# A change to a kernel

A Trainium2 kernel in raw Bass. Each change is traced through the code before it is run; then its result is given, and at the end why.

## The inputs

From the reference program:

~~~python
kernel_name = 'mk_seq_postln_d1_jaxref_r8_cdbf9e'
_drawn_inputs = setup_inputs
def setup_inputs(seed: int=0):
    np.random.seed(seed)
    _w = jnp.asarray
    def _L0_attn_setup():
        import jax, jax.numpy as jnp
        import numpy as np
        N_HEADS = 16
        HEAD_DIM = 64
        DIM = 128
        BATCH = 2
        SEQ = 256
        key = jax.random.key(seed)
        ks = jax.random.split(key, 6)
        hd = N_HEADS * HEAD_DIM
        scale_in = 1.0 / np.sqrt(DIM)
        scale_out = 1.0 / np.sqrt(hd)
        return {'x': jax.random.normal(ks[0], (BATCH, SEQ, DIM), dtype=jnp.float32), 'Wq': jax.random.normal(ks[1], (DIM, hd), dtype=jnp.float32) * scale_in, 'Wk': jax.random.normal(ks[2], (DIM, hd), dtype=jnp.float32) * scale_in, 'Wv': jax.random.normal(ks[3], (DIM, hd), dtype=jnp.float32) * scale_in, 'Wo': jax.random.normal(ks[4], (hd, DIM), dtype=jnp.float32) * scale_out, 'bo': jnp.zeros((DIM,), dtype=jnp.float32)}
    _L0_attn_in = _L0_attn_setup()
    def _L0_ffn_setup():
        import jax, jax.numpy as jnp
        import numpy as np
        TOP_K = 2
        key = jax.random.key(seed)
        k1, k2, k3, k4 = jax.random.split(key, 4)
        B, S, H, F, E = (2, 256, 128, 352, 8)
        hidden_states = jax.random.normal(k1, (B, S, H), dtype=jnp.float32)
        wqkv = jax.random.normal(k2, (3 * E, H), dtype=jnp.float32) * 0.02
        w1 = jax.random.normal(k3, (E, 2 * F, H), dtype=jnp.float32) * 0.02
        w2 = jax.random.normal(k4, (E, H, F), dtype=jnp.float32) * 0.02
        return {'hidden_states': hidden_states, 'wqkv': wqkv, 'w1': w1, 'w2': w2}
    _L0_ffn_in = _L0_ffn_setup()
    _d = {'L0_attn_x': _L0_attn_in['x'], 'L0_attn_Wq': _L0_attn_in['Wq'], 'L0_attn_Wk': _L0_attn_in['Wk'], 'L0_attn_Wv': _L0_attn_in['Wv'], 'L0_attn_Wo': _L0_attn_in['Wo'], 'L0_attn_bo': _L0_attn_in['bo'], 'L0_ffn_wqkv': _L0_ffn_in['wqkv'], 'L0_ffn_w1': _L0_ffn_in['w1'], 'L0_ffn_w2': _L0_ffn_in['w2']}
    _x0 = _d['L0_attn_x']
    _d['L0_attn_x'] = jax.random.normal(jax.random.fold_in(jax.random.key(seed), 1), (2, 1024, 128), dtype=_x0.dtype)
    del _x0
    return _d
def setup_inputs(seed=0):
    import zlib
    import numpy as np
    out = dict(_drawn_inputs(seed))
    spreads = {'L0_attn_bo': (0.0, 0.1)}
    factors = {'L0_ffn_wqkv': 8.0, 'L0_ffn_w1': 8.0, 'L0_ffn_w2': 8.0}
    for name, (base, spread) in spreads.items():
        noise = np.random.default_rng([zlib.crc32(name.encode()), seed]).standard_normal(out[name].shape)
        drawn = base * np.exp(spread * noise) if base else spread * noise
        out[name] = jnp.asarray(drawn.astype(out[name].dtype))
    for name, factor in factors.items():
        out[name] = (out[name] * factor).astype(out[name].dtype)
    return out
~~~

## The kernel

This version passes the check below. Parts that the changes do not touch are left out, as marked.

~~~python
from contextlib import ExitStack
import concourse.bass as bass
from concourse import mybir
ALU = mybir.AluOpType
ACT = mybir.ActivationFunctionType
AX = mybir.AxisListType
F32 = mybir.dt.float32
F32R = mybir.dt.float32r
F16 = mybir.dt.float16
I32 = mybir.dt.int32
P = 128
B, S, D = 2, 1024, 128
H, HD = 16, 64
E, F = 8, 352
T = B * S // P
TB = S // P
PAIRS = B * H // 2
VW = 2 * HD + 1
EPS = 1e-5
SCALE = HD ** -0.5
EXP_BIAS = 4.0
V_TOP = 32768.0
QK_TOP = 4096.0
XW_TOP = 16384.0
MAX_UNIT = 32768.0
QK_UNIT = QK_TOP / (D * XW_TOP * XW_TOP)
V_UNIT = V_TOP / (D * XW_TOP * XW_TOP)
CH = 8
PCH = 2 * CH
HALF = PAIRS // 2
LEAD_S = 3
LEAD_M = 14
PRO_MISC = 9
PRO_V = T
assert LEAD_M + 2 == PRO_V
JOBS = {0: ("values", 0), 1: ("maxima", 1), 2: ("project", 0), 4: ("project", 1), 6: ("project", 2), 8: ("project", 3),
        10: ("maxima", 0), 11: ("turn", 0), 12: ("add", 0), 13: ("turn", 1), 14: ("add", 1), 15: ("values", 1)}
FRONT_JOBS = {(9, 15): ("turnx", 0), (10, 9): ("turnx", 1), (10, 15): ("mix", 0), (11, 0): ("mix", 1), (13, 0): ("rank", 0)}
FRONT_WORK = (("vector", 9, 0, "statistics", 0), ("vector", 9, 0, "statistics", 1), ("vector", 9, 1, "statistics", 2),
# ... lines 40 to 55 left out
SEND_AT = {(14, 2): 0, (14, 6): 1, (14, 10): 2, (14, 14): 3, **{(15, n - 3): n for n in range(4, 2 * TB)}}
LAST_LOW = PCH * (PAIRS - 1) + 2
HIGH_W1_AT = {(14, 1): 0, (14, 4): 1, (14, 6): 2, (14, 9): 3, (14, 11): 4, (14, 14): 5, (15, 13): 6, (15, 14): 7}
LOW_W1_AT = {(15, 5): 0, (15, 6): 1, (15, 7): 2, (15, 9): 3, (15, 10): 4, (15, 11): 5, (15, 14): 6, (15, 15): 7}
LATE_WORK = {0: (("values", 0),), 1: (("sums", 1), ("ratio", 0), ("best", 0), ("margin", 0)),
# ... lines 61 to 64 left out
LATE_RANK = 6
LATE_LOGITS = 3
LATE_SEND = 8
FRONT_SCALAR = {(11, 10): "products", (12, 5): "logits"}
PIECES = ((0, 3), (3, 6), (6, 8))
PAD = 4
NBB = T + E - 1
ROW = D + 2
WORK = 6 * H * HD + 2 * T * P + 4 * S
NOWHERE = 1 << 20
F_CHUNKS = [(0, 128), (128, 128), (256, 96)]
def jobs_of(pp):
    def has(kind, k):
        if kind == "project":
            return pp + 2 < PAIRS
        if kind == "maxima":
            return k == 1 or pp + 1 < PAIRS
        if kind == "values":
            return pp < HALF
        return pp > 0
# ... lines 85 to 88 left out
def first_job(pp):
    return PRO_MISC + sum(len(jobs_of(i)) for i in range(pp))
def front_job(kind, k):
    for (pair, slot), job in FRONT_JOBS.items():
        if job == (kind, k):
            return first_job(pair) + jobs_of(pair)[slot][2]
def projected(pp):
    return first_job(pp) + 1 + max(number for kind, _, number in jobs_of(pp).values() if kind == "project")
def spreads(a, pairs):
    return 96 * pairs - (64 if a == 0 else 0)
def value_tile(j):
    batch, j = divmod(j, 2 * TB)
    h, i = divmod(j, TB)
    return batch * TB + i, h
class Front:
    def __init__(self, nc, ctx, y, v, work):
        sb = lambda name, shape, dt: ctx.enter_context(nc.sbuf_tensor(name, shape, dt))
        sem = lambda name: ctx.enter_context(nc.semaphore(name))
# ... lines 107 to 130 left out
        self.before = sb("before", [P, P], F32)
# ... lines 132 to 154 left out
    def then(self, engine, name, ins):
        self.steps[name] += 1
        ins.then_inc(self.s_chain[name], 1)
        engine.wait_ge(self.s_chain[name], self.steps[name])
    def number(self, kind, k):
        return [work[3:] for work in FRONT_WORK].index((kind, k))
    def parts_before(self, b, name, number):
        if b == 1:
            return number - self.number("multiply", 0)
        return sum(work[0] == name for work in FRONT_WORK[:number])
    def wait_before(self, engine, b, number):
        for name, done in self.s_part[b].items():
            before = self.parts_before(b, name, number)
            if before:
                engine.wait_ge(done, before)
    def wait_part(self, engine, b, kind, k):
        number = self.number(kind, k)
        name = FRONT_WORK[number][0] if b == 0 else "vector"
        engine.wait_ge(self.s_part[b][name], self.parts_before(b, name, number + 1))
FRONT_CONSTANTS = 9
# ... lines 175 to 200 left out
def row_ids(nc, f, b, done):
    for k in range(2):
        nc.gpsimd.iota(f.rows[b][:, k, :, D:D + 1].rearrange("p t c -> p (t c)").bitcast(I32), pattern=[[2 * P, TB]],
                       base=2 * S * b + k, channel_multiplier=2).then_inc(done, 1)
HALF_ONE = 0x5F3759DF
REFINED = 3
def root_of(nc, unit, then, f, tiles, step):
    variance, root, square = f.mv[:, tiles, 1], f.rstd[:, tiles], f.square[:, tiles]
    if step == 0:
        return unit.tensor_scalar(root.bitcast(I32), square.bitcast(I32), -1.0, float(HALF_ONE), ALU.mult, ALU.add)
    then(unit.tensor_tensor(square, root, root, ALU.mult))
    then(unit.tensor_tensor(square, square, variance, ALU.mult))
    then(unit.tensor_scalar(square, square, -0.5, 1.5, ALU.mult, ALU.add))
    return unit.tensor_tensor(root, root, square, ALU.mult)
def halve_of(nc, f, tiles):
    return nc.vector.tensor_scalar(f.square[:, tiles].bitcast(I32), f.mv[:].bitcast(I32)[:, tiles, 1], 1, None,
                                   ALU.logical_shift_right)
def shift_of(nc, unit, then, f, tiles):
    then(unit.tensor_tensor(f.shift[:, tiles], f.mv[:, tiles, 0], f.rstd[:, tiles], ALU.mult))
    return unit.tensor_scalar(f.shift[:, tiles], f.shift[:, tiles], -1.0, None, ALU.mult)
def statistics_of(nc, f, tiles):
    for t in tiles:
        ins = nc.vector.bn_stats(f.stats[:, t, :], f.y[:, t, :])
    return ins
def spread_of(nc, f, tiles):
    for t in tiles:
        ins = nc.vector.bn_aggr(f.mv[:, t, :], f.stats[:, t, :])
    return ins
def front_part(nc, engine, name, f, b, kind, k):
    unit = nc.gpsimd if name == "pool" else nc.vector
    then = lambda ins: f.then(engine, name, ins)
    tiles = slice(b * TB, (b + 1) * TB)
# ... lines 233 to 236 left out
    both = lambda x: x.unsqueeze(1).broadcast_to([P, 2, TB, E])
    ranks = f.rank[:].unsqueeze(1).broadcast_to([P, TB, E])
    g, one, hot, prod = f.g, f.one, f.hot, f.prod
    def compared(out, left, right, op):
        if name == "vector":
            return unit.tensor_tensor(out, left, right, op)
        then(unit.tensor_tensor(out, left, right, ALU.subtract))
        return unit.tensor_scalar(out, out, 0.0, None, op)
# ... lines 245 to 267 left out
        slot, half = divmod(k, 2)
# ... lines 269 to 353 left out
def front_at(nc, engine, name, f, pp, s):
    for on, pair, step, kind, k in FRONT_WORK:
        if (on, pair, step) == (name, pp, s):
            front_part(nc, engine, name, f, 0, kind, k)
def send_row(nc, f, io, b, n):
    t, slot = divmod(n, 2)
    nc.gpsimd.indirect_dma_start(
        io["sorted"][:, :], bass.IndirectOffsetOnAxis(f.where_i[:, b, slot, t:t + 1], 0),
        f.rows[b][:, slot, t, :], None).then_inc(f.s_sent[b], 16)
def front_mix(nc, f, out, tiles):
    for i in tiles:
        mm = nc.tensor.matmul(out[:, i * 3 * E:(i + 1) * 3 * E], f.x1T[:, i * P:(i + 1) * P], f.wg[:], start=True, stop=True)
    return mm
def front_rank(nc, f, out):
    nc.tensor.matmul(out[:, 0:TB * E], f.before[:], f.chosen[:, PAD:, :].rearrange("p t e -> p (t e)"),
                     start=True, stop=False)
    nc.tensor.matmul(out[:, 0:TB * E], f.ones[:], f.cum[:, 0, PAD - 1:PAD + TB - 1, :].rearrange("p t e -> p (t e)"),
                     start=False, stop=True)
    return nc.tensor.matmul(out[:, TB * E:TB * E + E], f.ones[:], f.cum[:, 0, PAD + TB - 1, :], start=True, stop=True)
def front_exp(nc, act, f, b, kind):
    f.wait_part(act, b, "subtract" if kind == "products" else "margin", 0)
    part = f.prod if kind == "products" else f.g[:, 4]
    nc.scalar.activation(part, part, ACT.Exp).then_inc(f.s_gexp, 1)
def attention(nc, io, mem):
    f = mem["front"]
    with ExitStack() as ctx:
        sb = lambda name, shape, dt: ctx.enter_context(nc.sbuf_tensor(name, shape, dt))
        sem = lambda name: ctx.enter_context(nc.semaphore(name))
# ... lines 382 to 409 left out
        aoT = sb("aoT", [P, 4, P], F32)
        sps = ctx.enter_context(nc.psum_tensor("sps", [P, 2, 1024], F32))
        mps = ctx.enter_context(nc.psum_tensor("mps", [P, 1024], F32))
        pair_bank = ctx.enter_context(nc.psum_tensor("pair_bank", [P, 2, 512], F32))
        ops, misc = pair_bank[:, 0, :], pair_bank[:, 1, :]
        early_mps = [mps[:], pair_bank[:].rearrange("p n c -> p (n c)")]
        O = ops[:, 0:4 * (HD + 1)].rearrange("p (q c) -> p q c", c=HD + 1)
# ... lines 417 to 438 left out
        s_whi, s_wlo, s_xhi, s_xlo = sem("s_whi"), sem("s_wlo"), sem("s_xhi"), sem("s_xlo")
# ... lines 440 to 444 left out
            def spread_head(par, a, hi=hi, lo=lo):
                r = slice(HD * a, HD * a + HD)
                for dst, src in ((q_hh[0:HD, par, a, :], hi[r, 0, :]), (q_hh[HD:P, par, a, :], hi[r, 0, :]),
                                 (q_lm[0:HD, par, a, :], lo[r, 0, :]), (k_hl[0:HD, par, a, :], hi[r, 1, :]),
                                 (k_hl[HD:P, par, a, :], lo[r, 1, :]), (k_h1[0:HD, par, a, :], hi[r, 1, :])):
                    sp.dma_start(dst, src).then_inc(s_head[a], 16)
# ... lines 451 to 494 left out
        def _(pe):
            def scores(pp, a, c, n):
# ... lines 497 to 505 left out
                for kt in range(2):
# ... lines 507 to 509 left out
                    mm = nc.tensor.matmul(out, k_h1[0:HD + 1, par, a, k], q_lm[0:HD + 1, par, a, q],
                                          start=False, stop=True)
                mm.then_inc(s_scores, 1)
            def maxima(item):
                pp, i = divmod(item, PCH)
# ... lines 515 to 526 left out
                for kh in range(2):
                    mm = nc.tensor.matmul(out[:, kh * 512:(kh + 1) * 512], q_hh[:, par, a, qt * P:(qt + 1) * P],
                                          k_hl[:, par, a, kh * 512:(kh + 1) * 512], start=True, stop=True)
                mm.then_inc(s_maxmm, 1)
            def three_products(out, a, b):
                a_hi, a_lo = a
                b_hi, b_lo = b
                nc.tensor.matmul(out, a_hi, b_hi, start=True, stop=False)
                nc.tensor.matmul(out, a_hi, b_lo, start=False, stop=False)
                return nc.tensor.matmul(out, a_lo, b_hi, start=False, stop=True)
            def values_of(j, out):
                t, h = value_tile(j)
                x, w = slice(t * P, (t + 1) * P), slice(h * 512, (h + 1) * 512)
                return three_products(out, (xT_hi[:, x], xT_lo[:, x]), (w_hi[:, 2, w], w_lo[:, 2, w]))
            def early_values(j):
                if j >= 4:
                    pe.wait_ge(s_v32, j - 3)
                else:
                    pe.wait_ge(s_used, 5 + j)
                values_of(j, sps[:, j // 2 % 2, j % 2 * 512:(j % 2 + 1) * 512]).then_inc(s_vps, 1)
            def project(pp, k, out):
                batch, it = divmod(pp, HALF)
                x = slice(batch * S + k % 2 * 512, batch * S + k % 2 * 512 + 512)
                w = slice(it * P, (it + 1) * P)
                return three_products(out, (w_hi[:, k // 2, w], w_lo[:, k // 2, w]), (xT_hi[:, x], xT_lo[:, x]))
            def turn_maxima(a, job, items):
                pe.wait_ge(s_mx, items)
                pe.wait_ge(s_used, job)
                nc.tensor.transpose(misc[0:TB, 0:P], mx[:, a, :], mem["ident"][:]).then_inc(s_misc, 1)
            def turn_output(par, half, job, units):
                pe.wait_ge(s_oevac, units)
                pe.wait_ge(s_used, job)
                for q in range(4):
                    mm = nc.tensor.transpose(misc[:, q * P:(q + 1) * P], mem["ao"][:, par, 4 * half + q, :],
                                             mem["ident"][:])
                mm.then_inc(s_misc, 1)
            def turn_tokens(half, job):
                f.wait_part(pe, 0, "apply", 2 * half + 1)
                pe.wait_ge(s_used, job)
                for q in range(4):
                    mm = nc.tensor.transpose(misc[:, q * P:(q + 1) * P], mem["y"][:, 4 * half + q, :], mem["ident"][:])
                mm.then_inc(s_misc, 1)
            def project_output(par, job, loads):
                pe.wait_ge(s_wo, loads)
                pe.wait_ge(s_used, job)
                for q in range(4):
                    mm = nc.tensor.matmul(misc[:, q * P:(q + 1) * P], aoT[:, q, :], mem["wo"][:, par, :],
                                          start=True, stop=True)
                mm.then_inc(s_misc, 1)
            def values(pp, a, c, n):
                batch, it = divmod(pp, HALF)
# ... lines 578 to 587 left out
                for kt in range(2):
                    vt = v[:, batch * TB + 2 * kk + kt, 2 * it + a, :]
                    for q in range(4):
# ... lines 591 to 595 left out
                        mm = nc.tensor.matmul(O[:, q, :], pl[:, buf, w], vt[:, 0:HD + 1], start=False,
                                              stop=(kk == CH // 2 - 1 and kt == 1 and q == 3), skip_group_check=True)
                mm.then_inc(s_pv, 1)
            pe.wait_ge(s_ident, 1)
            pe.wait_ge(s_top, 4)
            nc.tensor.transpose(misc[0:4, 0:P], tops[:], mem["ident"][:]).then_inc(s_topT, 1)
            pe.wait_ge(s_high, 2)
            pe.wait_ge(s_four, 1)
            nc.tensor.matmul(ops[:, 0:4], ones4[:], spread_tops[:], start=True, stop=True).then_inc(s_alltop, 1)
            pe.wait_ge(s_xhi, 1)
            pe.wait_ge(s_xlo, 1)
            for k in range(4):
                if k % 2 == 0:
# ... lines 609 to 627 left out
            for n in range(LEAD_S):
                pe.wait_ge(s_v32, PRO_V - 2 if n == 0 else PRO_V)
                scores(0, 0, n, n)
            pe.wait_ge(s_xlo, 2)
            value = PRO_V
            for pp in range(PAIRS):
# ... lines 634 to 671 left out
        def _(act):
            def exps(n):
                act.wait_ge(s_scores, n + 1)
                nc.scalar.activation(p32[:, n % 4, :], sps[:, n % 2, :], ACT.Exp, bias=EXP_BIAS, scale=escale[:, 0:1])
                nc.scalar.activation(ph[:, n % 4, :], sps[:, n % 2, :], ACT.Exp, bias=EXP_BIAS,
                                     scale=escale[:, 0:1]).then_inc(s_exp, 1)
            def send_max(par, a, jobs, sent):
                act.wait_ge(s_used, jobs)
                if sent:
                    act.wait_ge(s_negm, sent)
                act.dma_start(q_lm[HD:HD + 1, par, a, :], negm[:, a, :]).then_inc(s_negm, 16)
            def round_piece(k, job, pairs, src=misc[:], hi=hi):
                if pairs and k == 0:
                    for a in range(2):
                        act.wait_ge(s_head[a], spreads(a, pairs))
                act.wait_ge(s_misc, job + 1)
                nc.scalar.activation(hi[:, k // 2, k % 2 * 512:(k % 2 + 1) * 512], src, ACT.Copy,
                                     scale=QK_UNIT).then_inc(s_hi, 1)
            def take_turned(job):
                act.wait_ge(s_misc, job + 1)
                nc.scalar.activation(aoT[:].rearrange("p q t -> p (q t)"), misc[:], ACT.Copy,
                                     scale=vinv[:, 0:1]).then_inc(s_used, 1)
            def value_rows(j):
                t, h = value_tile(j)
                return v[:, t, h * H // 2:(h + 1) * H // 2, 0:HD]
            def early_high_values(j):
                act.wait_ge(s_vps, j + 1)
                if j >= 4:
                    act.wait_ge(s_vlo, j - 3)
                src = sps[:, j // 2 % 2, j % 2 * 512:(j % 2 + 1) * 512]
                nc.scalar.activation(value_rows(j), src.rearrange("p (h c) -> p h c", c=HD), ACT.Copy,
                                     scale=V_UNIT).then_inc(s_vhi, 1)
                nc.scalar.activation(v32[:, j % 4, :], src, ACT.Copy, scale=V_UNIT).then_inc(s_v32, 1)
            def high_values(j, job):
                act.wait_ge(s_misc, job + 1)
                nc.scalar.activation(value_rows(j), misc[:].rearrange("p (h c) -> p h c", c=HD), ACT.Copy,
                                     scale=V_UNIT).then_inc(s_vhi, 1)
            def high_weights(k):
                nc.scalar.activation(w_hi[:, k, :], w_raw[k], ACT.Copy, scale=scales[:, k + 1:k + 2]).then_inc(s_whi, 1)
            act.wait_ge(s_bound, 2)
            nc.scalar.activation(xT_hi[:, 0:S], xT[:, 0:S], ACT.Copy, scale=scales[:, 0:1]).then_inc(s_xhi, 1)
            high_weights(0)
            high_weights(1)
# ... lines 715 to 720 left out
            for k in range(4):
                round_piece(k, 4 + k, 0, p1_banks[k], hi1)
            nc.scalar.activation(xT_hi[:, S:], xT[:, S:], ACT.Copy, scale=scales[:, 0:1]).then_inc(s_xhi, 1)
            for t in range(PRO_V):
                early_high_values(t)
                if t == TB + 2:
                    send_max(0, 0, PRO_MISC, None)
            for a in range(2):
                act.wait_ge(s_head[a], spreads(a, 2))
            act.wait_ge(s_xlo, 2)
            act.wait_ge(s_scaled, 2)
            for n in range(LEAD_S):
# ... lines 733 to 736 left out
            for pp in range(PAIRS):
                par = pp % 2
                jobs, job = jobs_of(pp), first_job(pp)
                for s in range(PCH):
# ... lines 741 to 753 left out
                    if (pp, s) in HIGH_W1_AT:
                        e = HIGH_W1_AT[pp, s]
                        act.wait_ge(f.s_w1, 16 * E)
                        for a in range(2):
                            act.wait_ge(s_head[a], spreads(a, PAIRS))
                        nc.scalar.copy(f.w1_hi[:, e, :], f.w1[:, e, :]).then_inc(f.s_w1hi, 1)
                    front_at(nc, act, "scalar", f, pp, s)
                    if (pp, s) in FRONT_SCALAR:
# ... lines 762 to 764 left out
        def _(pool):
            def low_parts(n):
                pool.wait_ge(s_exp, n + 1)
                nc.gpsimd.tensor_tensor(pl[:, n % 4, :], p32[:, n % 4, :], ph[:, n % 4, :],
                                        ALU.subtract).then_inc(s_subp, 1)
            nc.gpsimd.memset(mem["ident"][:], 0.0).then_inc(s_zero, 1)
            pool.wait_ge(s_zero, 1)
            nc.gpsimd.affine_select(out=mem["ident"][:], in_=mem["ident"][:], compare_op=ALU.not_equal, fill=1.0,
# ... lines 773 to 782 left out
            def early_low_values(j):
                t, h = value_tile(j)
                rows = v[:, t, h * H // 2:(h + 1) * H // 2, :]
                pool.wait_ge(s_v32, j + 1)
                nc.gpsimd.tensor_tensor(rows[:, :, HD + 1:VW], v32[:, j % 4, :].rearrange("p (h c) -> p h c", c=HD),
                                        rows[:, :, 0:HD], ALU.subtract).then_inc(s_vlo, 1)
            pool.wait_ge(s_bound, 2)
            pool.wait_ge(s_w[2], 16)
            nc.gpsimd.tensor_scalar(w32[:], w_raw[2], scales[:, 3:4], None, ALU.mult).then_inc(s_wv32, 1)
            pool.wait_ge(s_whi, 3)
            pool.wait_ge(s_wv32, 1)
            nc.gpsimd.tensor_tensor(w_lo[:, 2, :], w32[:], w_hi[:, 2, :], ALU.subtract).then_inc(s_wvlo, 1)
            pool.wait_ge(s_x, 16)
            pool.wait_ge(s_bo, 16)
# ... lines 797 to 818 left out
        def _(dve):
            def reduce_max(item):
                pp, i = divmod(item, PCH)
                dve.wait_ge(s_maxmm, item + 1)
                src = early_mps[item % 2] if item < LEAD_M else mps[:]
                nc.vector.tensor_reduce(mx[:, i // TB, i % TB:i % TB + 1], src, AX.X, ALU.max).then_inc(s_mx, 1)
            def last_low_parts(n):
                dve.wait_ge(s_exp, n + 1)
                nc.vector.tensor_tensor(pl[:, n % 4, :], p32[:, n % 4, :], ph[:, n % 4, :],
                                        ALU.subtract).then_inc(s_subv, 1)
            def low_values(j):
                t, h = value_tile(j)
                rows = v[:, t, h * H // 2:(h + 1) * H // 2, :]
                dve.wait_ge(s_vhi, j + 1)
                nc.vector.scalar_tensor_tensor(
                    out=rows[:, :, HD + 1:VW], in0=misc[:].rearrange("p (h c) -> p h c", c=HD), scalar=V_UNIT,
                    in1=rows[:, :, 0:HD], op0=ALU.mult, op1=ALU.subtract)\
                    .then_inc(s_used, 1)
            def rest_of_piece(k, pieces, src=misc[:], hi=hi, lo=lo):
                dve.wait_ge(s_hi, pieces)
                cols = slice(k % 2 * 512, (k % 2 + 1) * 512)
                nc.vector.scalar_tensor_tensor(out=lo[:, k // 2, cols], in0=src, scalar=QK_UNIT,
                                               in1=hi[:, k // 2, cols], op0=ALU.mult,
                                               op1=ALU.subtract).then_inc(s_used, 1)
            def negate_maxima(a, job, sent):
                if sent is not None:
                    dve.wait_ge(s_negm, sent)
                dve.wait_ge(s_misc, job + 1)
                nc.vector.tensor_scalar(negm[:, a, :], misc[0:TB, 0:P], -1.0 / MAX_UNIT, None,
                                        ALU.mult).then_inc(s_used, 1)
            def add_output(pp, half, job):
                dve.wait_ge(s_misc, job + 1)
                tiles = slice(pp // HALF * TB + 4 * half, pp // HALF * TB + 4 * half + 4)
                y = mem["y"][:, tiles, :]
                nc.vector.tensor_tensor(y, misc[:].rearrange("p (q d) -> p q d", q=4), y, ALU.add).then_inc(s_used, 1)
            def normalise(par, a, half, unit):
                dve.wait_ge(s_pv, 4 * unit + 4)
                nc.vector.reciprocal(rec[:], O[:, :, HD]).then_inc(s_rec, 1)
                dve.wait_ge(s_rec, unit + 1)
                nc.vector.tensor_tensor(mem["ao"][:, par, 4 * half:4 * half + 4, a * HD:(a + 1) * HD], O[:, :, 0:HD],
                                        rec[:].unsqueeze(2).broadcast_to([P, 4, HD]),
                                        ALU.mult).then_inc(s_oevac, 1)
            def take_front(kind, half, job):
                dve.wait_ge(s_misc, job + 1)
                if kind == "turnx":
                    nc.vector.tensor_copy(f.x1T[:, 512 * half:512 * half + 512], misc[:]).then_inc(s_used, 1)
                if kind == "mix":
                    nc.vector.tensor_copy(f.mixed[:, 4 * half:4 * half + 4, :].rearrange("p t c -> p (t c)"),
                                          misc[:, half * 12 * E:(half + 1) * 12 * E]).then_inc(s_used, 1)
                if kind == "rank":
                    nc.vector.tensor_copy(f.ranked[:], misc[:, 0:TB * E + E]).then_inc(s_used, 1)
                dve.wait_ge(s_used, job + 1)
            def low_inputs(batch):
                x = slice(batch * S, (batch + 1) * S)
                dve.wait_ge(s_xhi, batch + 1)
                nc.vector.scalar_tensor_tensor(out=xT_lo[:, x], in0=xT[:, x], scalar=scales[:, 0:1], in1=xT_hi[:, x],
                                               op0=ALU.mult, op1=ALU.subtract).then_inc(s_xlo, 1)
            def low_weights(k):
                dve.wait_ge(s_whi, k + 1)
                nc.vector.scalar_tensor_tensor(out=w_lo[:, k, :], in0=w_raw[k], scalar=scales[:, k + 1:k + 2],
                                               in1=w_hi[:, k, :], op0=ALU.mult, op1=ALU.subtract).then_inc(s_wlo, 1)
            nc.vector.memset(v[:, :, :, HD:HD + 1].rearrange("p t h o -> p (t h) o"), 1.0).then_inc(s_ones, 1)
            for column, loaded, part in ((1, s_w[0], w_raw[0]), (0, s_xT, xT), (2, s_w[1], w_raw[1]), (3, s_w[2], w_raw[2])):
# ... lines 882 to 890 left out
            nc.vector.tensor_scalar(spread_tops[:], mem["ident"][0:4, 0:4], highest[:, 0:1], None,
                                    ALU.mult).then_inc(s_high, 1)
# ... lines 893 to 918 left out
            for pp in range(PAIRS):
                par = pp % 2
                jobs, job = jobs_of(pp), first_job(pp)
                for s in range(PCH):
# ... lines 923 to 949 left out
                    if (pp, s) in LOW_W1_AT:
                        e = LOW_W1_AT[pp, s]
                        dve.wait_ge(f.s_w1hi, e + 1)
                        nc.vector.tensor_tensor(f.w1_lo[:, e, :], f.w1[:, e, :], f.w1_hi[:, e, :],
                                                ALU.subtract).then_inc(f.s_w1lo, 1)
                    front_at(nc, dve, "vector", f, pp, s)
                late = jobs.get(PCH - 1, (None, 0, 0))
                late = (late[0], late[1], late[2] - len(jobs))
                normalise(par, 1, 1, 4 * pp + 3)
def mixture(nc, io, mem):
    f = mem["front"]
    YB = 16
    FINAL = NBB + 8
    PARTS = 8 + REFINED
    with ExitStack() as ctx:
        sb = lambda name, shape, dt: ctx.enter_context(nc.sbuf_tensor(name, shape, dt))
        sem = lambda name: ctx.enter_context(nc.semaphore(name))
        y = mem["y"]
        f.rows.append(sb("rows1", [P, 2, TB, ROW], F32))
        aoT = mem["flat"][:, T * H * VW - 2048:].bitcast(F32).rearrange("p (h c) -> p h c", h=2)
# ... lines 970 to 972 left out
        xb = sb("xb", [P, NBB, ROW], F32)
        x_hi = sb("x_hi", [P, 2, P], F32R)
        x_lo = sb("x_lo", [P, 2, P], F32R)
        silu = sb("silu", [P, 2, F], F32)
        he = sb("he", [P, 2, F], F32)
        heT = sb("heT", [P, 2, 3 * P], F32)
        yb = free[:, 2 * T * D:2 * T * D + YB * D].rearrange("p (n d) -> p n d", n=YB)
        back = free[:, 0:2 * T * D].rearrange("p (t s d) -> p t s d", t=T, s=2)
        bank = ctx.enter_context(nc.psum_tensor("bank", [P, 8, 512], F32))
        tps = bank[:, 6:8, :]
        mps = bank[:, 2, 0:TB * 3 * E]
        a_of = lambda i: bank[:, 0 if i % 2 == 0 else 6, 0:F]
        g_of = lambda i: bank[:, 1 if i % 2 == 0 else 7, 0:F]
        x_of = lambda i: bank[:, 2 + i % 2, 0:P]
        heT_bank, y_bank, rank_bank = bank[:, 4, 0:3 * P], bank[:, 5, 0:D], bank[:, 5, 2 * D:2 * D + TB * E + E]
        s_ao, s_aoT, s_wout = sem("s_ao"), sem("s_aoT"), sem("s_wout")
        s_w2 = sem("s_w2")
        s_turn, s_taken, s_mixmm, s_mixed = sem("s_turn"), sem("s_taken"), sem("s_mixmm"), sem("s_mixed")
        s_rank, s_ranked, s_ids = sem("s_rank"), sem("s_ranked"), sem("s_ids1")
        s_spread, s_root, s_shifted, s_rows1 = sem("s_spread"), sem("s_root"), sem("s_shifted"), sem("s_rows1")
        s_normed = [sem("s_normed_act"), sem("s_normed_dve")]
        s_xb = [sem(f"s_xb{k}") for k in range(NBB)]
        s_gone = [sem(f"s_gone{k}") for k in range(NBB)]
        s_back = [sem(f"s_back{k}") for k in range(T // 4)]
        s_xt, s_xhi, s_xlo, s_h, s_silu = (sem(n) for n in ("s_xt", "s_xhi", "s_xlo", "s_h", "s_silu"))
# ... lines 998 to 1002 left out
        def _(sp):
            def fetch_second_weights():
                for c, (off, n) in enumerate(F_CHUNKS):
                    sp.dma_start(w2[0:n, :, c, :], io["w2T"][:, off:off + n, :].rearrange(
                        "e p h -> p e h")).then_inc(s_w2, 16)
            def fetch_block(i):
                sp.dma_start(xb[:, i % NBB, :], io["sorted"][i * P:(i + 1) * P, :]).then_inc(s_xb[i % NBB], 16)
            def fetch_home(k):
                sp.dma_start(back[:, 4 * k:4 * k + 4], io["home"][4 * k * 2 * P:(4 * k + 4) * 2 * P, :].rearrange(
                    "(t p s) d -> p t s d", p=P, s=2)).then_inc(s_back[k], 16)
            out = io["out"].rearrange("b (t p) d -> p (b t) d", p=P)
            def store(k):
                sp.wait_ge(s_final, min(4 * k + 4, T - 2))
                if k == 3:
                    sp.wait_ge(s_final_dve, 1)
                sp.dma_start(out[:, 4 * k:4 * k + 4, :], y[:, 4 * k:4 * k + 4, :]).then_inc(s_out, 16)
# ... lines 1019 to 1039 left out
        def _(pe):
            for half in range(2):
                for q in range(4):
                    tr = nc.tensor.transpose(bank[:, half, q * P:(q + 1) * P], mem["ao"][:, 1, 4 * half + q, :],
                                             mem["ident"][:])
                tr.then_inc(s_ao, 1)
            for half in range(2):
                pe.wait_ge(s_aoT, half + 1)
                for q in range(4):
                    mm = nc.tensor.matmul(bank[:, 3 + half, q * D:(q + 1) * D], aoT[:, half, q * P:(q + 1) * P],
                                          mem["wo"][:, 1, :], start=True, stop=True)
                mm.then_inc(s_wout, 1)
            for half in range(2):
                pe.wait_ge(s_normed[half], 1)
                for q in range(4):
                    tr = nc.tensor.transpose(tps[:, half, q * P:(q + 1) * P], y[:, TB + 4 * half + q, :], mem["ident"][:])
                tr.then_inc(s_turn, 1)
            pe.wait_ge(f.s_wg, 16)
            for half in range(2):
                pe.wait_ge(s_taken, half + 1)
                mm = front_mix(nc, f, mps, range(4 * half, 4 * half + 4))
            mm.then_inc(s_mixmm, 1)
            def turn_block(i):
                pe.wait_ge(s_xb[i % NBB], 16 * (i // NBB) + 16)
                if i >= 2:
                    pe.wait_ge(s_xlo, i - 1)
                nc.tensor.transpose(x_of(i), xb[:, i % NBB, 0:D], mem["ident"][:]).then_inc(s_xt, 1)
            def hidden(i, owner_of):
                pe.wait_ge(s_xlo, i + 1)
                if i >= 2:
                    pe.wait_ge(s_he, i - 1)
                for out, o in ((a_of(i), 0), (g_of(i), F)):
                    w_hi = w1_hi[:, bass.ds(owner_of, 1), o:o + F].rearrange("p e f -> p (e f)")
                    w_lo = w1_lo[:, bass.ds(owner_of, 1), o:o + F].rearrange("p e f -> p (e f)")
                    nc.tensor.matmul(out, x_hi[:, i % 2, :], w_hi, start=True, stop=False)
                    nc.tensor.matmul(out, x_hi[:, i % 2, :], w_lo, start=False, stop=False)
                    mm = nc.tensor.matmul(out, x_lo[:, i % 2, :], w_hi, start=False, stop=True)
                mm.then_inc(s_h, 1)
            def turn_hidden(i):
                pe.wait_ge(s_he, i + 1)
                if i >= 1:
                    pe.wait_ge(s_heT, i)
                for c, (off, n) in enumerate(F_CHUNKS):
                    tr = nc.tensor.transpose(heT_bank[0:n, c * P:(c + 1) * P], he[:, i % 2, off:off + n], mem["ident"][:])
                tr.then_inc(s_het, 1)
            def down(i, owner_of):
                if i >= 1:
                    pe.wait_ge(s_yb, i)
                if i == LATE_RANK:
                    f.wait_part(pe, 1, "count", 0)
                    front_rank(nc, f, rank_bank).then_inc(s_rank, 1)
                pe.wait_ge(s_heT, i + 1)
                if i == LATE_RANK:
                    pe.wait_ge(s_ranked, 1)
                for c, (off, n) in enumerate(F_CHUNKS):
                    w = w2[0:n, bass.ds(owner_of, 1), c, :].rearrange("p e d -> p (e d)")
                    mm = nc.tensor.matmul(y_bank, heT[0:n, i % 2, c * P:(c + 1) * P], w, start=(c == 0),
                                          stop=(c == len(F_CHUNKS) - 1))
                mm.then_inc(s_ymm, 1)
            f.wait_part(pe, 0, "owner", 1)
            pe.wait_ge(s_mixed, 1)
            turn_block(0)
            turn_block(1)
            pe.wait_ge(f.s_w1lo, E)
            pe.wait_ge(s_w2, 16 * len(F_CHUNKS))
            owners = {}
            for i in range(B * NBB + 2):
                if i == NBB:
                    f.wait_part(pe, 1, "owner", 1)
                if i < B * NBB:
                    owners[i] = pe.value_load(f.owner_i[0:1, i:i + 1], min_val=0, max_val=E - 1)
                    hidden(i, owners[i])
# ... lines 1112 to 1114 left out
                    turn_hidden(i - 1)
                if i >= 2:
                    down(i - 2, owners[i - 2])
        @block.scalar
        def _(act):
            for half in range(2):
                act.wait_ge(s_ao, half + 1)
                nc.scalar.activation(aoT[:, half, :], bank[:, half, :], ACT.Copy,
                                     scale=mem["vinv"][:, 0:1]).then_inc(s_aoT, 1)
            act.wait_ge(s_spread, 1)
            nc.scalar.activation(f.rstd[:, TB:], f.mv[:, TB:, 1], ACT.Sqrt, bias=EPS).then_inc(s_root, 1)
            act.wait_ge(s_shifted, 1)
            for t in range(TB, TB + 4):
                ins = nc.scalar.activation(y[:, t, :], y[:, t, :], ACT.Identity, bias=f.shift[:, t:t + 1],
                                           scale=f.rstd[:, t:t + 1])
            ins.then_inc(s_normed[0], 1)
            for half in range(2):
                act.wait_ge(s_turn, half + 1)
                nc.scalar.copy(f.x1T[:, half * 512:(half + 1) * 512], tps[:, half, :]).then_inc(s_taken, 1)
            act.wait_ge(s_mixmm, 1)
            nc.scalar.copy(f.mixed[:].rearrange("p t c -> p (t c)"), mps).then_inc(s_mixed, 1)
            front_exp(nc, act, f, 1, "products")
            def take_block(i):
                act.wait_ge(s_xt, i + 1)
                if i >= 2:
                    act.wait_ge(s_h, i - 1)
                nc.scalar.copy(x_hi[:, i % 2, :], x_of(i)).then_inc(s_xhi, 1)
            def silus(i):
                act.wait_ge(s_h, i + 1)
                if i >= 2:
                    act.wait_ge(s_he, i - 1)
                nc.scalar.activation(silu[:, i % 2, :], a_of(i), ACT.Silu).then_inc(s_silu, 1)
            def take_hidden(i):
                act.wait_ge(s_het, i + 1)
                if i >= 2:
                    act.wait_ge(s_ymm, i - 1)
                nc.scalar.copy(heT[:, i % 2, 0:2 * P], heT_bank[:, 0:2 * P])
                nc.scalar.copy(heT[0:F - 2 * P, i % 2, 2 * P:], heT_bank[0:F - 2 * P, 2 * P:]).then_inc(s_heT, 1)
            def weigh(i):
                act.wait_ge(s_ymm, i + 1)
                if i >= YB:
                    act.wait_ge(s_gone[(i - YB) % NBB], 16 * ((i - YB) // NBB + 1))
                nc.scalar.activation(yb[:, i % YB, :], y_bank, ACT.Copy,
                                     scale=xb[:, i % NBB, D + 1:D + 2]).then_inc(s_yb, 1)
            def apply_norm(t):
                act.wait_ge(s_ready, 1)
                nc.scalar.activation(y[:, t, :], y[:, t, :], ACT.Identity, bias=f.shift[:, t:t + 1],
                                     scale=f.rstd[:, t:t + 1]).then_inc(s_final, 1)
            take_block(0)
            take_block(1)
            for i in range(B * NBB + 2):
                if i < B * NBB:
                    silus(i)
                if i + 2 < B * NBB:
                    take_block(i + 2)
                if 1 <= i < B * NBB + 1:
                    take_hidden(i - 1)
                if i >= 2:
                    weigh(i - 2)
# ... lines 1174 to 1195 left out
            def send_rows():
                pool.wait_ge(s_ids, 2)
                pool.wait_ge(s_rows1, 4)
                f.wait_part(pool, 1, "weight", 0)
                f.wait_part(pool, 1, "where", 1)
                for n in range(2 * TB):
                    send_row(nc, f, io, 1, n)
# ... lines 1203 to 1205 left out
                pool.wait_ge(s_yb, i + 1)
                nc.gpsimd.indirect_dma_start(
                    io["home"][:, :], bass.IndirectOffsetOnAxis(xb[:, i % NBB, D:D + 1].bitcast(I32), 0),
                    yb[:, i % YB, :], None, bounds_check=2 * T * P - 1, oob_is_err=False).then_inc(s_gone[i % NBB], 16)
        @block.vector
        def _(dve):
            def add_output(half):
                tiles = slice(TB + 4 * half, TB + 4 * half + 4)
                dve.wait_ge(s_wout, half + 1)
                f.then(dve, "vector", nc.vector.tensor_tensor(y[:, tiles, :], bank[:, 3 + half, :].rearrange(
                    "p (q d) -> p q d", q=4), y[:, tiles, :], ALU.add))
            then = lambda ins: f.then(dve, "vector", ins)
            part = lambda kind, k=0: front_part(nc, dve, "vector", f, 1, kind, k)
            def factors(tiles, n):
                dve.wait_ge(s_root, n)
                then(nc.vector.reciprocal(f.rstd[:, tiles], f.rstd[:, tiles]))
                then(nc.vector.scalar_tensor_tensor(out=f.shift[:, tiles], in0=f.mv[:, tiles, 0], scalar=-1.0,
                                                    in1=f.rstd[:, tiles], op0=ALU.mult, op1=ALU.mult))
            def apply_here(tiles):
                for t in tiles:
                    ins = nc.vector.tensor_scalar(y[:, t, :], y[:, t, :], f.rstd[:, t:t + 1], f.shift[:, t:t + 1],
                                                  ALU.mult, ALU.add)
                return ins
            add_output(0)
            then(statistics_of(nc, f, range(TB, TB + 4)))
            add_output(1)
            then(statistics_of(nc, f, range(TB + 4, T)))
            spread_of(nc, f, range(TB, T)).then_inc(s_spread, 1)
            factors(slice(TB, T), 1)
            nc.vector.tensor_copy(f.square[:, 0:1], f.shift[:, TB:TB + 1]).then_inc(s_shifted, 1)
            apply_here(range(TB + 4, T)).then_inc(s_normed[1], 1)
            dve.wait_ge(s_mixed, 1)
            part("multiply")
            part("top")
            part("subtract")
            def take_ranks():
                dve.wait_ge(s_rank, 1)
                nc.vector.tensor_copy(f.ranked[:], rank_bank).then_inc(s_ranked, 1)
                dve.wait_ge(s_ranked, 1)
            def split_block(i):
                dve.wait_ge(s_xhi, i + 1)
                nc.vector.tensor_tensor(x_lo[:, i % 2, :], x_of(i), x_hi[:, i % 2, :], ALU.subtract).then_inc(s_xlo, 1)
            def gated(i):
                dve.wait_ge(s_silu, i + 1)
                if i >= 2:
                    dve.wait_ge(s_het, i - 1)
                nc.vector.tensor_tensor(he[:, i % 2, :], silu[:, i % 2, :], g_of(i), ALU.mult).then_inc(s_he, 1)
            def final_part(b, step):
                if step < 4:
                    k, slot = 2 * b + step // 2, step % 2
                    group = slice(4 * k, 4 * k + 4)
# ... lines 1257 to 1262 left out
                    then(spread_of(nc, f, range(b * TB, (b + 1) * TB)))
                if step >= 7:
                    if step == 7:
                        then(nc.vector.tensor_scalar(f.mv[:, b * TB:(b + 1) * TB, 1], f.mv[:, b * TB:(b + 1) * TB, 1],
                                                     EPS, None, ALU.add))
                        then(halve_of(nc, f, slice(b * TB, (b + 1) * TB)))
                    then(root_of(nc, nc.vector, then, f, slice(b * TB, (b + 1) * TB), step - 7))
                if step == PARTS - 1:
                    shift_of(nc, nc.vector, then, f, slice(b * TB, (b + 1) * TB)).then_inc(s_ready, 1)
            split_block(0)
            split_block(1)
            part("sums", 0)
            part("invert")
            for i in range(B * NBB):
                gated(i)
                if i + 2 < B * NBB:
                    split_block(i + 2)
                for kind, k in LATE_WORK.get(i, ()):
                    if (kind, k) == ("over", 0):
                        take_ranks()
# ... lines 1283 to 1296 left out
def bass_transformer_layer_moe(nc, x, xT, Wq, Wk, Wv, Wo, bo, wqkvT, w1T, w2T, out):
    io = dict(x=x, xT=xT, Wq=Wq, Wk=Wk, Wv=Wv, Wo=Wo, bo=bo, wqkvT=wqkvT, w1T=w1T, w2T=w2T, out=out)
    io["sorted"] = nc.dram_tensor("sorted", [B * NBB * P, ROW], F32, kind="Internal").ap()
    io["home"] = nc.dram_tensor("home", [2 * T * P, D], F32, kind="Internal").ap()
    with ExitStack() as ctx:
        sb = lambda name, shape, dt: ctx.enter_context(nc.sbuf_tensor(name, shape, dt))
        mem = {
            "pad": sb("pad", [P, ROW], F32),
            "s_padded": ctx.enter_context(nc.semaphore("s_padded")),
            "ident": sb("ident", [P, P], F32),
# ... lines 1307 to 1312 left out
            "s_ids": ctx.enter_context(nc.semaphore("s_ids")),
# ... lines 1314 to 1318 left out
def kernel(L0_attn_x, L0_attn_Wq, L0_attn_Wk, L0_attn_Wv, L0_attn_Wo, L0_attn_bo, L0_ffn_wqkv, L0_ffn_w1, L0_ffn_w2):
# ... lines 1320 to 1333 left out
    for name, a in ins.items():
        a = np.ascontiguousarray(a)
        arrays[f"in_{name}"] = a
        args.append(nc.dram_tensor(f"in_{name}", a.shape, mybir.dt.from_np(a.dtype), kind="ExternalInput").ap())
    args.append(nc.dram_tensor("out_0", (B, S, D), F32, kind="ExternalOutput").ap())
# ... lines 1339 to 1342 left out
~~~

## The check

Each version is built for the chip and then run in the instruction-level simulator with its race detector on. The run must end, and the outputs must be finite and agree with the reference within bounds. A version can fail by a data race, a semaphore race, a deadlock, NaN or inf, wrong values, a read of memory that it has not written, or a refusal by the build. The simulator fills memory that was never written with NaN and refuses most reads of bytes that still belong to an earlier tile.

## Change 1, to the kernel above

~~~diff
--- before.py
+++ after.py
@@ -980,7 +980,7 @@
         back = free[:, 0:2 * T * D].rearrange("p (t s d) -> p t s d", t=T, s=2)
         bank = ctx.enter_context(nc.psum_tensor("bank", [P, 8, 512], F32))
         tps = bank[:, 6:8, :]
-        mps = bank[:, 2, 0:TB * 3 * E]
+        mps = bank[:, 4, 0:TB * 3 * E]
         a_of = lambda i: bank[:, 0 if i % 2 == 0 else 6, 0:F]
         g_of = lambda i: bank[:, 1 if i % 2 == 0 else 7, 0:F]
         x_of = lambda i: bank[:, 2 + i % 2, 0:P]
@@ -1049,6 +1049,13 @@
                     mm = nc.tensor.matmul(bank[:, 3 + half, q * D:(q + 1) * D], aoT[:, half, q * P:(q + 1) * P],
                                           mem["wo"][:, 1, :], start=True, stop=True)
                 mm.then_inc(s_wout, 1)
+            def turn_block(i):
+                pe.wait_ge(s_xb[i % NBB], 16 * (i // NBB) + 16)
+                if i >= 2:
+                    pe.wait_ge(s_xlo, i - 1)
+                nc.tensor.transpose(x_of(i), xb[:, i % NBB, 0:D], mem["ident"][:]).then_inc(s_xt, 1)
+            turn_block(0)
+            turn_block(1)
             for half in range(2):
                 pe.wait_ge(s_normed[half], 1)
                 for q in range(4):
@@ -1059,11 +1066,6 @@
                 pe.wait_ge(s_taken, half + 1)
                 mm = front_mix(nc, f, mps, range(4 * half, 4 * half + 4))
             mm.then_inc(s_mixmm, 1)
-            def turn_block(i):
-                pe.wait_ge(s_xb[i % NBB], 16 * (i // NBB) + 16)
-                if i >= 2:
-                    pe.wait_ge(s_xlo, i - 1)
-                nc.tensor.transpose(x_of(i), xb[:, i % NBB, 0:D], mem["ident"][:]).then_inc(s_xt, 1)
             def hidden(i, owner_of):
                 pe.wait_ge(s_xlo, i + 1)
                 if i >= 2:
@@ -1079,6 +1081,8 @@
                 pe.wait_ge(s_he, i + 1)
                 if i >= 1:
                     pe.wait_ge(s_heT, i)
+                else:
+                    pe.wait_ge(s_mixed, 1)
                 for c, (off, n) in enumerate(F_CHUNKS):
                     tr = nc.tensor.transpose(heT_bank[0:n, c * P:(c + 1) * P], he[:, i % 2, off:off + n], mem["ident"][:])
                 tr.then_inc(s_het, 1)
@@ -1097,9 +1101,6 @@
                                           stop=(c == len(F_CHUNKS) - 1))
                 mm.then_inc(s_ymm, 1)
             f.wait_part(pe, 0, "owner", 1)
-            pe.wait_ge(s_mixed, 1)
-            turn_block(0)
-            turn_block(1)
             pe.wait_ge(f.s_w1lo, E)
             pe.wait_ge(s_w2, 16 * len(F_CHUNKS))
             owners = {}
@@ -1121,6 +1122,13 @@
                 act.wait_ge(s_ao, half + 1)
                 nc.scalar.activation(aoT[:, half, :], bank[:, half, :], ACT.Copy,
                                      scale=mem["vinv"][:, 0:1]).then_inc(s_aoT, 1)
+            def take_block(i):
+                act.wait_ge(s_xt, i + 1)
+                if i >= 2:
+                    act.wait_ge(s_h, i - 1)
+                nc.scalar.copy(x_hi[:, i % 2, :], x_of(i)).then_inc(s_xhi, 1)
+            take_block(0)
+            take_block(1)
             act.wait_ge(s_spread, 1)
             nc.scalar.activation(f.rstd[:, TB:], f.mv[:, TB:, 1], ACT.Sqrt, bias=EPS).then_inc(s_root, 1)
             act.wait_ge(s_shifted, 1)
@@ -1134,11 +1142,6 @@
             act.wait_ge(s_mixmm, 1)
             nc.scalar.copy(f.mixed[:].rearrange("p t c -> p (t c)"), mps).then_inc(s_mixed, 1)
             front_exp(nc, act, f, 1, "products")
-            def take_block(i):
-                act.wait_ge(s_xt, i + 1)
-                if i >= 2:
-                    act.wait_ge(s_h, i - 1)
-                nc.scalar.copy(x_hi[:, i % 2, :], x_of(i)).then_inc(s_xhi, 1)
             def silus(i):
                 act.wait_ge(s_h, i + 1)
                 if i >= 2:
@@ -1160,8 +1163,6 @@
                 act.wait_ge(s_ready, 1)
                 nc.scalar.activation(y[:, t, :], y[:, t, :], ACT.Identity, bias=f.shift[:, t:t + 1],
                                      scale=f.rstd[:, t:t + 1]).then_inc(s_final, 1)
-            take_block(0)
-            take_block(1)
             for i in range(B * NBB + 2):
                 if i < B * NBB:
                     silus(i)
@@ -1231,6 +1232,11 @@
             add_output(1)
             then(statistics_of(nc, f, range(TB + 4, T)))
             spread_of(nc, f, range(TB, T)).then_inc(s_spread, 1)
+            def split_block(i):
+                dve.wait_ge(s_xhi, i + 1)
+                nc.vector.tensor_tensor(x_lo[:, i % 2, :], x_of(i), x_hi[:, i % 2, :], ALU.subtract).then_inc(s_xlo, 1)
+            split_block(0)
+            split_block(1)
             factors(slice(TB, T), 1)
             nc.vector.tensor_copy(f.square[:, 0:1], f.shift[:, TB:TB + 1]).then_inc(s_shifted, 1)
             apply_here(range(TB + 4, T)).then_inc(s_normed[1], 1)
@@ -1242,9 +1248,6 @@
                 dve.wait_ge(s_rank, 1)
                 nc.vector.tensor_copy(f.ranked[:], rank_bank).then_inc(s_ranked, 1)
                 dve.wait_ge(s_ranked, 1)
-            def split_block(i):
-                dve.wait_ge(s_xhi, i + 1)
-                nc.vector.tensor_tensor(x_lo[:, i % 2, :], x_of(i), x_hi[:, i % 2, :], ALU.subtract).then_inc(s_xlo, 1)
             def gated(i):
                 dve.wait_ge(s_silu, i + 1)
                 if i >= 2:
@@ -1269,8 +1272,6 @@
                     then(root_of(nc, nc.vector, then, f, slice(b * TB, (b + 1) * TB), step - 7))
                 if step == PARTS - 1:
                     shift_of(nc, nc.vector, then, f, slice(b * TB, (b + 1) * TB)).then_inc(s_ready, 1)
-            split_block(0)
-            split_block(1)
             part("sums", 0)
             part("invert")
             for i in range(B * NBB):
~~~

### Trace

1. Hunks in order.
 - `mps` moves from bank 2 to bank 4, columns 0:192.
 - PE: `turn_block` is defined after the `s_wout` matmuls, and `turn_block(0)`, `turn_block(1)` run there. They read `xb`, write banks 2 and 3, and raise `s_xt`.
 - PE: the old definition goes.
 - PE: `turn_hidden(0)` gains `pe.wait_ge(s_mixed, 1)`.
 - PE: the old `wait_ge(s_mixed, 1)` and both old calls go.
 - ACT: `take_block(0)`, `take_block(1)` move ahead of the Sqrt (banks 2 and 3, `x_hi`, `s_xhi`); the old definition and calls go.
 - DVE: `split_block(0)`, `split_block(1)` move to after `s_spread` (banks 2 and 3, `x_lo`, `s_xlo`); the old ones go.

2. `mps` in bank 4. The earlier user is `bank[:, 3 + half, ...]` at half=1, 512 columns, read by `add_output(1)`. Can `front_mix` overwrite it too early? PE waits `s_taken` 1, which ACT raises after `s_turn` 1, after `s_normed[0]`, after `s_shifted`. DVE raises `s_shifted` after `add_output(1)`, whose `f.then` waits for its completion. The read is finished, so this reuse closes.

3. The later user of bank 4 is `heT_bank`. `turn_hidden(0)` now waits `s_mixed` 1, raised by ACT's copy out of `mps`. Later trips such as i=20 follow it on PE. No overlap remains there.

4. The removed `s_mixed` wait also stood before `hidden(0)`, `hidden(1)`. `a_of(0)`, `g_of(0)` are banks 0 and 1, read by ACT into `aoT`; PE waited `s_aoT` 2. `a_of(1)`, `g_of(1)` are banks 6 and 7, the `tps` banks; PE waits `s_taken` 2 before the second `front_mix`. Both are ordered without `s_mixed`.

5. Does the new order make a cycle? PE `turn_block(0)` waits `s_xb[0] >= 16`, `turn_block(1)` waits `s_xb[1] >= 16`. ACT waits `s_xt` 1 and 2, DVE waits `s_xhi` 1 and 2. DVE raises `s_spread` before its splits, ACT takes it after its takes. Then `s_root`, `s_shifted`, `s_normed`, and only then PE's `s_turn`. That chain is acyclic provided the fetches do not need a later event. The SP issue sequence is left out, as are the mixture's first pool lines, so that proviso is unseen.

6. `turn_block(0)` writes bank 2, columns 0:128. Within this block nothing printed uses bank 2 before it: transposes used 0 and 1, the output matmuls 3 and 4. `mps` has left it. The first write is clear.

7. `turn_block(1)` writes `x_of(1) = bank[:, 3, 0:128]`. Who last used bank 3? The half=0 output matmuls wrote `bank[:, 3, 0:512]` and raised `s_wout` to 1. DVE reads it in `add_output(0)`: `dve.wait_ge(s_wout, half + 1)`, then a `tensor_tensor` over all of `bank[:, 3, :]`. What tells PE this read is done? After `s_wout` 1, PE's waits are `s_aoT` 2 (raised by ACT from banks 0 and 1), `s_xb[0]` 16 and `s_xb[1]` 16. For i<2 the `s_xlo` wait is skipped. None of them comes from DVE's read.

8. Could `s_xb[1]` carry that order? It is raised by `fetch_block(1)`, a read of `sorted` rows 128:256 into `xb[:, 1, :]`. Those rows concern batch 0, sent by `SEND_AT` during attention pairs 14 and 15, before this block. `add_output(0)` works on `y[:, 8:12]` of batch 1, which the fetch does not touch. A wait on it could exist only in the unseen SP lines, and the data flow asks for none.

9. In the former order `turn_block(1)` came after `s_normed[half]` and `s_mixed`, both past `add_output(0)`; the move takes that cover away. The Trainium skill's PSUM page says a TensorE write and a VectorE read in one bank and quadrant at the same time raise `PSUM_COLLISION`. Here even the columns 0:128 overlap. If the transpose lands first, `y` for tile 8 takes a token block instead of the projection.

10. Remaining moves. `x_hi[:, 0:2]`, `x_lo[:, 0:2]` are written before any `hidden`; `hidden(0)` waits `s_xlo` 1, `hidden(1)` waits 2. `turn_block(2)` waits `s_xlo` 1, and for it ACT's `take_block(2)` waits `s_h` 1. `split_block(1)` reads bank 3 after `add_output(0)` in DVE order with the `f.then` wait. The last trip, block 29, uses `s_xlo` 28, unchanged. Counts hold; operands keep their engines and memories.

11. Weighing: the printed waits leave PE's transpose into bank 3 unordered against DVE's read in `add_output(0)`. That is a missing order on every schedule as a race detector sees it, and it comes before any wrong value is compared. Deadlock has no printed support. The forecast is a data race on PSUM bank 3, with the unseen SP waits as the only doubt.

Verdict before the run: it fails with a data race (chance of passing: 10 in 100).

### Result

The version failed with a data race.

~~~text
PsumBankConflict: PSUM bank conflict (core 0): DVE READ(bank) and the earlier PE WRITE(bank) both use PSUM bank 3, partitions 0-31, and nothing orders them: the earlier instruction is PE instruction #8279 and engine DVE is only synchronized with PE instructions through #8273.
Prior Instruction I-13304 :  PE Matmult wait:S[s_xb1]>=16 out=[dt.float32@bank_set+1536:[[4096, 128], [1, 128]]] in=[dt.float32@ident_set:[[128, 128], [1, 128]], dt.float32@xb_set+130:[[2990, 128], [1, 128]]] start_tensor_calc=True stop_tensor_calc=True is_transpose=True tile_size=(128, 128) tile_position=(0, 0)  update:S[s_xt]++1
Current Instruction I-17148 : DVE TensorTensor wait:S[s_wout]>=1 out=[dt.float32@y_set+1024:[[2048, 128], [1, 512]]] in=[dt.float32@bank_set+1536:[[4096, 128], [1, 512]], dt.float32@y_set+1024:[[2048, 128], [1, 512]]] op=AluOpType.add  update:S[s_vector_chain]++1
~~~

## Trying a fix

Step 7 found this fault. PE I-13304, waiting `s_xb1` 16, is the moved `turn_block(1)`; DVE I-17148, waiting `s_wout` 1, is `add_output(0)`, both on bank 3. Moving the output products to banks 4 and 5 separates them without delaying the early turn.

~~~diff
--- before.py
+++ after.py
@@ -1047,5 +1047,5 @@
                 pe.wait_ge(s_aoT, half + 1)
                 for q in range(4):
-                    mm = nc.tensor.matmul(bank[:, 3 + half, q * D:(q + 1) * D], aoT[:, half, q * P:(q + 1) * P],
+                    mm = nc.tensor.matmul(bank[:, 4 + half, q * D:(q + 1) * D], aoT[:, half, q * P:(q + 1) * P],
                                           mem["wo"][:, 1, :], start=True, stop=True)
                 mm.then_inc(s_wout, 1)
@@ -1214,5 +1214,5 @@
                 tiles = slice(TB + 4 * half, TB + 4 * half + 4)
                 dve.wait_ge(s_wout, half + 1)
-                f.then(dve, "vector", nc.vector.tensor_tensor(y[:, tiles, :], bank[:, 3 + half, :].rearrange(
+                f.then(dve, "vector", nc.vector.tensor_tensor(y[:, tiles, :], bank[:, 4 + half, :].rearrange(
                     "p (q d) -> p q d", q=4), y[:, tiles, :], ALU.add))
             then = lambda ins: f.then(dve, "vector", ins)
~~~

Bank 3 then has no printed user before `turn_block(1)`. Banks 4 and 5 are reused by `mps`, `heT_bank`, `y_bank` and `rank_bank` only after PE's `s_taken` waits, which follow both `add_output` calls through `s_shifted`. No count or allocation changes. A left-out early user of bank 5, or a fault hidden behind the first, remains possible, but the printed orders favour a pass. Chance of passing: 89 in 100.

The patched version passed the check.

The pass confirms that splitting the banks closes the reported race and that no second fault shows in the simulator; the patched version was not run on a chip. The patch cures the fault, adds no wait and gives up no part of the change. "no printed user" of bank 3 holds within `mixture` only: the tensors of `attention` fill all eight banks. A PE wait for `s_spread` 1 before `turn_block(1)` would also order the pair, but it would hold that turn back until both adds have completed.

## Why change 1 failed

As far as other engines go, a PE write may reuse a PSUM bank once a wait on PE covers every earlier read or write by another engine in the quadrants that it writes. The rule comes from the message and from the Trainium skill's PSUM page; `s_wout`, which PE raises itself, cannot say that DVE's read is over. Before the change, `s_normed[0]` carried that order: it follows `s_shifted`, which DVE raises after both adds have completed. A chip could return wrong values: a colliding reader mostly gets wrong data, and an early transpose overwrites part of the product.

The trace in hindsight. Step 7 decided it, with step 9 naming the lost cover. Step 10 is false in "The last trip, block 29" and "`s_xlo` 28": T = 16, NBB = 16 + 8 - 1 = 23, B * NBB = 46, so the last block is 45 and `turn_block(45)` waits for `s_xlo` 44. The finding does not depend on it. Steps 5, 8 and 11 left a doubt about SP's omitted lines; the message settles it for the race, since nothing orders the pair. The pass of the patched version shows that the moved calls do not deadlock in the simulator. No second fault was named.

To carry over. When a PE write into a PSUM bank is moved earlier, list the earlier reads and writes of that bank by other engines, in the quadrants that it writes, and find the wait on PE that, directly or through a chain, covers the end of each; a semaphore raised by PE's own earlier matmul, or by an unrelated DMA, does not supply it.
